# A change to a kernel

A Trainium2 kernel in raw Bass. Each change is traced through the code before it is run; then its result is given, and at the end why.

## The inputs

From the reference program:

~~~python
kernel_name = 'mk_decoder_preln_d2_seqx_r4_310a38'
~~~

The reference program's inputs, by name, type and shape:

~~~text
x: float32 [2, 1024, 256]
ctx_1024: float32 [2, 154, 256]
mask_SxS2_bk0: bool [1024, 154]
L0_attn_norm_g: float32 [256]
L0_attn_norm_b: float32 [256]
L0_attn_qw: float32 [256, 256]
L0_attn_kw: float32 [256, 256]
L0_attn_vw: float32 [256, 256]
L0_attn_ow: float32 [256, 256]
L0_attn_ob: float32 [256]
L0_attn_ffn_norm_g: float32 [256]
L0_attn_ffn_norm_b: float32 [256]
L0_attn_w1: float32 [512, 256]
L0_attn_b1: float32 [512]
L0_attn_w2: float32 [256, 512]
L0_attn_b2: float32 [256]
L0_xattn_w_q: float32 [256, 256]
L0_xattn_w_k: float32 [256, 256]
L0_xattn_w_v: float32 [256, 256]
L0_xattn_w_o: float32 [256, 256]
L0_ffn_rhs: float32 [256, 256]
L1_attn_Wq: float32 [256, 256]
L1_attn_Wk: float32 [256, 256]
L1_attn_Wv: float32 [256, 512]
L1_attn_Wg: float32 [256, 512]
L1_attn_gk_w1: float32 [256, 16]
L1_attn_gk_w2: float32 [16, 256]
L1_attn_gk_b: float32 [256]
L1_attn_Wo: float32 [512, 256]
L1_attn_rms_w: float32 [128]
L1_xattn_wq: float32 [256, 256]
L1_xattn_wk: float32 [256, 256]
L1_xattn_wv: float32 [256, 256]
L1_xattn_wo: float32 [256, 256]
L1_ffn_w1: float32 [1024, 256]
L1_ffn_conv_w: float32 [1024, 1, 3]
L1_ffn_conv_b: float32 [1024]
L1_ffn_w2: float32 [256, 1024]
~~~

## The kernel

This version passes the check below. Parts that the changes do not touch are left out, as marked.

~~~python
from contextlib import ExitStack
import math
import numpy as np
import concourse.bass as bass
from concourse import mybir
F32 = mybir.dt.float32
BF16 = mybir.dt.bfloat16
U8 = mybir.dt.uint8
ALU = mybir.AluOpType
ACT = mybir.ActivationFunctionType
AXX = mybir.AxisListType.X
P = 128
B, T, D = 2, 1024, 256
N = B * T
NT = N // P
BLK = 512
NB = N // BLK
SUB = BLK // P
KD = D // P
# ... lines 20 to 22 left out
PAIR = 2 * CTX
# ... lines 24 to 26 left out
LR = 16
FH = 1024
NC = FH // P
EPS = 1e-5
# ... lines 31 to 36 stand in the diff
    g = np.exp(np.linspace(math.log(1 / 32), math.log(1 / 512), H).astype(np.float32)).astype(np.float32)
    return (np.float32(1.0) - g).astype(np.float64)
def constants():
    c = {}
# ... lines 41 to 43 left out
    c["ident"] = np.eye(P)
    c["group_mean"] = (p[:, None] // 16 == p[None, :] // 16) / 16.0
    c["parity"] = np.stack([(p // DH) % 2 == 0, (p // DH) % 2 == 1], 1)
    even = (dim_head % 2 == 0)
    c["col_parity"] = np.broadcast_to(np.stack([even, ~even]).reshape(1, 2 * D), (P, 2 * D))
# ... lines 49 to 55 left out
    c["decay"] = dm.reshape(P, -1)
    c["k_decay"] = g[dim_head][None, :] ** (P - 1 - p)[:, None]
    qd = np.stack([g[dim_head[kk * P:(kk + 1) * P]][:, None] ** (p + 1)[None, :] for kk in range(2)], 1)
    c["q_decay"] = (qd / math.sqrt(DH)).reshape(P, -1)
# ... lines 60 to 68 left out
    at = 0
# ... lines 70 to 85 left out
class Chain:
    def __init__(self, eng, sem):
        self.eng, self.sem, self.base, self.n, self.off = eng, sem, 0, 0, 0
    def begin(self, i, per):
        self.per, self.n, self.off = per, 0, i * per
# ... lines 91 to 94 left out
    def end(self, trips=1):
        assert self.n == self.per, (self.n, self.per)
        self.base += self.per * trips
        self.n, self.off = 0, 0
# ... lines 99 to 113 left out
def normalise(nc, R, dve, i, xn, last_sem):
    for s in range(SUB):
        ins = nc.vector.tensor_scalar(
            xn[:, s * D:(s + 1) * D], R.x[:, tokens(i, s)],
            R.mv[:, bass.ds(i * (2 * SUB) + 2 * s, 1)], R.rstd[:, bass.ds(i * SUB + s, 1)],
            ALU.subtract, ALU.mult)
    ins.then_inc(last_sem, 1)
def turn(nc, ps, xn, ident, last_sem, bank0=0):
    for k in range(KD):
        for s in range(SUB):
            ins = nc.tensor.transpose(ps[:, bank0 + k, s * P:(s + 1) * P],
                                      xn[:, s * D + k * P:s * D + (k + 1) * P], ident)
    ins.then_inc(last_sem, 1)
def carried(eng, sem):
    eng.sem_inc(sem, 1)
def block_stats(nc, R, chain, carrier, i):
    carried(chain.eng, carrier)
    for s in range(SUB):
        ins = nc.vector.bn_stats(R.st[:, 6 * s:6 * s + 6], R.x[:, tokens(i, s)])
    chain.link(ins)
    carried(chain.eng, carrier)
    for s in range(SUB):
        ins = nc.vector.bn_aggr(R.st_mv[:, 2 * s:2 * s + 2], R.st[:, 6 * s:6 * s + 6])
    chain.link(ins)
    chain.link(nc.vector.tensor_scalar(R.mv[:, bass.ds(i * (2 * SUB), 2 * SUB)], R.st_mv[:, :], 1.0, None, ALU.mult))
def rstd_stage(nc, R, name, loaded=False):
    R.sem.next_stage()
    with ExitStack() as ctx:
        var_ready = R.sem(f"{name}_var_ready")
        own = R.sem(f"{name}_own")
        rstd_done = R.sem(f"{name}_rstd_done")
        block = ctx.enter_context(nc.Block())
        @block.vector
# ... lines 147 to 152 stand in the diff
            dve.wait_ge(own, 1 + ONE)
            nc.vector.reciprocal(R.rv[:, :], R.rv[:, :]).then_inc(var_ready, 1)
        @block.scalar
        def _(act):
            act.wait_ge(var_ready, 1 + ONE)
            nc.scalar.activation(R.rstd[:, :], R.rv[:, :], ACT.Sqrt).then_inc(rstd_done, 1)
def load_stage(nc, R, A):
    R.sem.next_stage()
    with ExitStack() as ctx:
        own = R.sem("load_own")
        shift_rows = ctx.enter_context(nc.sbuf_tensor("shift_rows", [16, 4 * PAIR], F32))
        carrier = R.sem("load_carrier")
        block = ctx.enter_context(nc.Block())
        @block.gpsimd
        def _(pool):
            pool.wait_ge(R.s_c, FIRST_DMAS)
            nc.gpsimd.tensor_copy(R.ident_b[:, :], R.t["ident"][:, :])
# ... lines 170 to 191 stand in the diff
        def sem(n):
            return (R.sem(f"{name}_{n}"))
        def sb(n, w):
            return ctx.enter_context(nc.sbuf_tensor(f"{name}_{n}", [P, w], F32))
# ... lines 196 to 198 left out
        ps = ctx.enter_context(nc.psum_tensor(f"{name}_ps", [P, 512], F32))
        block = ctx.enter_context(nc.Block())
        v = lambda t: t[:, :].rearrange("p (q c) -> p q c", c=2)
        @block.vector
        def _(dve):
            chain = Chain(dve, own)
            chain.begin(0, 15)
# ... lines 206 to 230 left out
        def _(pe):
            pe.wait_ge(moments_ready, 1 + ONE)
            nc.tensor.matmul(ps[:, 0:8], R.t["group_mean"][:, :], gin[:, :], start=True, stop=True).then_inc(groups_ready, 1)
        @block.scalar
# ... lines 235 to 241 stand in the diff
            return (R.sem(f"ch_{n}"))
        xn_ready, y_saved, turned, xt_saved, own, carrier = (sem(n) for n in ("xn_ready", "y_saved", "turned", "xt_saved", "own", "carrier"))
# ... lines 244 to 260 stand in the diff
            with pool.Fori(0, NB) as i:
                pool.wait_ge(xn_ready, i + 1 + ONE)
                nc.gpsimd.tensor_tensor(
                    R.y[:, tokens(i, 0, SUB)].rearrange("p (s d) -> p s d", d=D),
                    xn[:, :].rearrange("p (s d) -> p s d", d=D),
                    R.t["ob"][:, :].unsqueeze(1).to_broadcast([P, SUB, D]), ALU.add).then_inc(y_saved, 1)
        @block.tensor
        def _(pe):
# ... lines 269 to 283 stand in the diff
RET_TAIL = "Y3 T3 B".split()
def retention_stage(nc, R):
    R.sem.next_stage()
    with ExitStack() as ctx:
        def sem(n):
            return (R.sem(f"ret_{n}"))
        def sb(n, w):
            return ctx.enter_context(nc.sbuf_tensor(f"ret_{n}", [P, w], F32))
        (xg_ready, q_ready, qk_ready, q_saved, k_saved, qd_ready, qn_ready, qroot_ready, kv_ready, ktok_saved, kroot_ready, v_ready,
         s_ready, a_ready, o_ready, o_saved, su_ready, state_ready, y_ready, y_made, yt_ready, yt_saved, y_kept, upd_own, own, rk_own, rq_own, carrier) = (
            sem(n) for n in "xg_ready q_ready qk_ready q_saved k_saved qd_ready qn_ready qroot_ready kv_ready ktok_saved kroot_ready v_ready "
            "s_ready a_ready o_ready o_saved su_ready state_ready y_ready y_made yt_ready yt_saved y_kept upd_own own rk_own rq_own carrier".split())
# ... lines 296 to 304 left out
        ps = ctx.enter_context(nc.psum_tensor("ret_ps", [P, 8, 512], F32))
        KV, Y, O, U = 4, 5, 6, 7
        W = R.t
        block = ctx.enter_context(nc.Block())
        less = lambda c: max(c - 1, 0) if isinstance(c, int) else c - 1
        def schedule(eng):
            for st in RET_HEAD:
                yield st[0], 0, 0, 0
            with eng.Fori(0, NB - 1) as i:
# ... lines 314 to 316 left out
                    yield st[0], s, ii, ii * SUB + s
            for st in RET_CHUNKS + RET_TAIL:
                s = int(st[1:] or 0)
# ... lines 320 to 326 stand in the diff
            for st, s, i, c in schedule(dve):
                b = s % 2
                if st == "X":
                    dve.wait_ge(kv_ready, i * SUB + ONE)
                    for k in range(KD):
                        ins = nc.vector.tensor_scalar(
                            xg[:, k * BLK:(k + 1) * BLK], R.xt[:, bass.ds(i * BLK + k * N, BLK)],
                            R.g_scale[:, bass.ds(i + k * 4, 1)], R.g_shift[:, bass.ds(i + k * 4, 1)], ALU.mult, ALU.add)
                    ins.then_inc(xg_ready, 1)
                    dve.wait_ge(state_ready, i * (SUB + 1) + ONE)
                    nc.vector.tensor_scalar(state[:, :], state[:, :], W["keep"][:, bass.ds(i, 1)], None, ALU.mult).then_inc(state_ready, 1)
                elif st == "J":
                    dve.wait_ge(qk_ready, i + 1 + ONE)
                    for par in range(2):
                        ins = nc.vector.tensor_scalar(kp[par][:, :].rearrange("p (k n) -> p k n", k=KD), ps[:, 2:4, :],
                                                      W["parity"][:, par:par + 1], None, ALU.mult)
# ... lines 343 to 349 left out
                elif st == "K":
# ... lines 351 to 359 left out
                        nc.vector.scalar_tensor_tensor(vp[b][par][:, :], vps, rk[:, 0:1], W["col_parity"][:, par * D:(par + 1) * D], ALU.mult, ALU.mult)
                    nc.vector.scalar_tensor_tensor(vd[b][:, :], vps, rk[:, 0:1], W["k_decay"][:, :], ALU.mult, ALU.mult).then_inc(v_ready, 1)
                elif st == "S":
                    dve.wait_ge(s_ready, c + 1 + ONE)
                    dve.wait_ge(o_ready, c + ONE)
                    for grp in range(4):
                        nc.vector.tensor_tensor(a[:, grp * 512:(grp + 1) * 512], ps[:, grp, :],
                                                W["decay"][:, grp * 512:(grp + 1) * 512], ALU.mult).then_inc(a_ready, 1)
                elif st == "O":
                    dve.wait_ge(su_ready, c + 1 + ONE)
                    dve.wait_ge(state_ready, c + i + 1 + ONE)
                    nc.vector.tensor_tensor(
                        upd[:, :].rearrange("p (k n) -> p k n", k=KD), ps[:, U, 0:D].rearrange("p (k n) -> p k n", k=KD),
                        W["same_head"][:, :].unsqueeze(1).to_broadcast([P, KD, P]), ALU.mult).then_inc(upd_own, 1)
                    dve.wait_ge(upd_own, c + 1 + ONE)
                    for k in range(KD):
                        ins = nc.vector.scalar_tensor_tensor(
                            state[:, k * P:(k + 1) * P], state[:, k * P:(k + 1) * P], W["chunk_decay"][:, k:k + 1],
# ... lines 378 to 387 left out
                elif st == "B":
                    dve.wait_ge(yt_saved, i * SUB + SUB + ONE)
                    carried(dve, carrier)
                    for k in range(KD):
                        ins = nc.vector.bn_stats(R.cst[:, bass.ds(i * 6 + k * 24, 6)], R.xt[:, bass.ds(i * BLK + k * N, BLK)])
# ... lines 393 to 399 stand in the diff
                    pool.wait_ge(o_ready, i * SUB + ONE)
                    for k in range(KD):
                        ins = nc.gpsimd.tensor_tensor(
                            qd[:, k * BLK:(k + 1) * BLK].rearrange("p (s n) -> p s n", n=P), qt[:, k * BLK:(k + 1) * BLK].rearrange("p (s n) -> p s n", n=P),
                            W["q_decay"][:, k * P:(k + 1) * P].unsqueeze(1).to_broadcast([P, SUB, P]), ALU.mult)
                    ins.then_inc(qd_ready, 1)
                elif st == "Y":
                    pool.wait_ge(y_made, c + 1 + ONE)
# ... lines 408 to 414 stand in the diff
                    pe.wait_ge(xg_ready, i + 1 + ONE)
                    pe.wait_ge(a_ready, i * SUB * 4 + ONE)
                    for n, w in enumerate(("qw", "kw")):
# ... lines 418 to 430 left out
                elif st == "K":
                    pe.wait_ge(ktok_saved, c + ONE)
                    pe.wait_ge(v_ready, c + ONE)
                    for k in range(KD):
                        ins = nc.tensor.matmul(ps[:, KV, :], xg[:, k * BLK + s * P:k * BLK + (s + 1) * P],
                                               W["kvw"][:, k * 512:(k + 1) * 512], start=(k == 0), stop=(k == KD - 1))
# ... lines 437 to 481 left out
                        ins = nc.tensor.matmul(ps[:, Y, 0:D], ot[:, kk * P:(kk + 1) * P], W["ow"][:, kk * D:(kk + 1) * D],
                                               start=(kk == 0), stop=(kk == KD - 1))
# ... lines 484 to 487 left out
                        ins = nc.tensor.transpose(ps[:, Y, k * P:(k + 1) * P], ynew[:, k * P:(k + 1) * P], W["ident"][:, :])
                    ins.then_inc(yt_ready, 1)
        @block.scalar
        def _(act):
            for st, s, i, c in schedule(act):
# ... lines 493 to 510 left out
                elif st == "A":
                    act.wait_ge(o_ready, c + 1 + ONE)
                    act.wait_ge(y_ready, c + ONE)
                    nc.scalar.activation(ot[:, :], ps[:, O, 0:D], ACT.Copy).then_inc(o_saved, 1)
                elif st == "T":
                    act.wait_ge(yt_ready, c + 1 + ONE)
                    for k in range(KD):
                        ins = nc.scalar.activation(R.xt[:, bass.ds(i * BLK + k * N + s * P, P)], ps[:, Y, k * P:(k + 1) * P], ACT.Copy)
                    ins.then_inc(yt_saved, 1)
FFN_STEPS = "H1 V0 H0 V1".split()
def ffn_stage(nc, R):
    R.sem.next_stage()
    with ExitStack() as ctx:
        def sem(n):
            return (R.sem(f"ffn_{n}"))
        def sb(n, w):
            return ctx.enter_context(nc.sbuf_tensor(f"ffn_{n}", [P, w], F32))
        xg_ready, h_ready, act_ready, out_ready, xy_added, x_done, own, carrier = (
            sem(n) for n in "xg_ready h_ready act_ready out_ready xy_added x_done own carrier".split())
        HB = BLK // 2
        xg, hs = ([sb(f"{n}{h}", w) for h in range(2)] for n, w in (("xg", KD * HB), ("hs", 4 * HB)))
        ps = ctx.enter_context(nc.psum_tensor("ffn_ps", [P, 8, 512], F32))
# ... lines 533 to 538 stand in the diff
                for st in FFN_STEPS:
                    h, ii = int(st[1]), i + 1 if st == "H0" else i
                    yield st[0], h, ii, ii * 2 + h
            for st in ("H1", "V0", "V1"):
                yield st[0], int(st[1]), NB - 1, (NB - 1) * 2 + int(st[1])
        @block.vector
        def _(dve):
# ... lines 546 to 552 stand in the diff
                            R.g_scale[:, bass.ds(i + k * 4, 1)], R.g_shift[:, bass.ds(i + k * 4, 1)], ALU.mult, ALU.add)
                    ins.then_inc(xg_ready, 1)
                else:
                    dve.wait_ge(out_ready, n + 1 + ONE)
                    dve.wait_ge(xy_added, i + 1 + ONE)
                    nc.vector.tensor_tensor(R.x[:, tokens(i, 2 * h, 2)], ps[:, OUT + h, :], R.x[:, tokens(i, 2 * h, 2)], ALU.add).then_inc(x_done, 1)
                    if h == 1:
                        dve.wait_ge(x_done, i * 2 + 2 + ONE)
                        chain.begin(i, 3)
                        block_stats(nc, R, chain, carrier, i)
        @block.gpsimd
        def _(pool):
            with pool.Fori(0, NB) as i:
                pool.wait_ge(xg_ready, i * 2 + 1 + ONE)
                nc.gpsimd.tensor_tensor(R.x[:, tokens(i, 0, SUB)], R.x[:, tokens(i, 0, SUB)], R.y[:, tokens(i, 0, SUB)],
                                        ALU.add).then_inc(xy_added, 1)
        @block.tensor
        def _(pe):
            for st, h, i, n in schedule(pe):
                if st == "H":
# ... lines 573 to 586 stand in the diff
                                                   W["w2"][:, m * D:(m + 1) * D], start=(m == 0), stop=(m == 3))
                    ins.then_inc(out_ready, 1)
        @block.scalar
        def _(act):
# ... lines 591 to 597 stand in the diff
                    ins.then_inc(act_ready, 1)
ROW0 = (0, MT[0], MT[0] + MT[1])
PROLOGUE = "X Q M0 M1 M2 M3 M4 M5 M6 M7 P".split()
UNITS = ("T0 T1 Q N0 T2 N1 M0 T3 N2 M1 T4 N3 M2 T5 M3 O W0 T6 M4 T7 M5 T8 M6 T9 M7 W1 T10 T11 F P W2".split(),
         "X T0 T1 N0 T2 N1 Q T3 N2 M0 T4 N3 M1 T5 M2 W0 T6 M3 T7 M4 T8 M5 T9 M6 W1 T10 M7 T11 F P W2".split())
EPILOGUE = "N0 N1 N2 N3 O".split()
def xattn_stage(nc, R, layer):
    zero_mask = layer == 0
    L = f"xa{layer}_"
    R.sem.next_stage()
    with ExitStack() as ctx:
        def sem(n):
            return (R.sem(L + n))
        def sb(n, w, dt=F32):
            return ctx.enter_context(nc.sbuf_tensor(L + n, [P, w], dt))
        (xn_ready, turned, xt_saved, c_copied, q_ready, q_saved, k_ready, k_saved, v_ready, v_saved,
         sc_ready, sc_copied, zero_found, sc_made, max_made, parts_ready, mt_ready, mt_saved, s_ready, nz_ready, t_ready,
         e_ready, w_ready, od_ready, o_saved, out_ready, x_done, mask_ready, mask_own, parts_own, o_own, tail_own,
         carrier, pool_carrier) = (
            sem(n) for n in "xn_ready turned xt_saved c_copied q_ready q_saved k_ready k_saved v_ready v_saved "
            "sc_ready sc_copied zero_found sc_made max_made parts_ready mt_ready mt_saved s_ready nz_ready t_ready "
            "e_ready w_ready od_ready o_saved out_ready x_done mask_ready mask_own parts_own o_own tail_own "
            "carrier pool_carrier".split())
        xn, xt, cs = sb("xn", SUB * D), sb("xt", KD * BLK), sb("cs", KD * PAIR)
# ... lines 622 to 631 left out
        ps = ctx.enter_context(nc.psum_tensor(L + "ps", [P, 8, 512], F32))
# ... lines 633 to 638 left out
        block = ctx.enter_context(nc.Block())
# ... lines 640 to 664 left out
        def _(dve):
            shifts, quotients, tail = Chain(dve, parts_own), Chain(dve, o_own), Chain(dve, tail_own)
            def maximum(u, m):
# ... lines 668 to 673 left out
                at = (m // 2) * 8 + (m % 2) * 4
                nc.vector.tensor_reduce(mx[:, at:at + 4].rearrange("p (g a) -> p g a", a=2), src, AXX, ALU.max).then_inc(max_made, 1)
            for st, n, i, kk, u in schedule(dve):
                if st == "X":
                    dve.wait_ge(turned, i + ONE)
# ... lines 679 to 717 left out
                elif st in ("T", "F") and zero_mask:
# ... lines 719 to 724 left out
                    for t in [n - 2] if st == "T" and n >= 2 else [10, 11] if st == "F" else []:
                        wd, part = MT[t // 4], slice((t % 4) * BLK, (t % 4 + 1) * BLK)
# ... lines 727 to 729 left out
                elif st == "N":
                    c = slice(n * P, (n + 1) * P)
                    dve.wait_ge(od_ready, u * 3 + 3 + ONE)
                    dve.wait_ge(o_saved, u * 4 + n + ONE)
                    dve.wait_ge(out_ready, i + ONE)
                    quotients.begin(u * 4 + n, 2 if zero_mask else 1)
# ... lines 736 to 741 left out
                elif st == "O":
                    dve.wait_ge(out_ready, i + 1 + ONE)
                    tail.begin(i, 4)
                    tail.link(nc.vector.tensor_tensor(
                        R.x[:, tokens(i, 0, SUB)].rearrange("p (b n) -> p b n", b=2), ps[:, OD:OD + 2, :],
                        R.x[:, tokens(i, 0, SUB)].rearrange("p (b n) -> p b n", b=2), ALU.add))
                    dve.sem_inc(x_done, 1)
# ... lines 749 to 755 stand in the diff
                    nc.gpsimd.tensor_copy(cs[:, :], W["ctx"][:, bass.ds(i * (KD * PAIR), KD * PAIR)]).then_inc(c_copied, 1)
                    if not zero_mask:
                        pool.wait_ge(mask_ready, i + ONE)
                        nc.gpsimd.tensor_copy(mf[:, :], W["mask"][:, bass.ds(i * (SUB * CTX), SUB * CTX)]).then_inc(mask_own, 1)
                        pool.wait_ge(mask_own, i * 2 + 1 + ONE)
                        carried(pool, pool_carrier)
                        nc.gpsimd.tensor_scalar(mf[:, :], mf[:, :], -1.0, BIG, ALU.add, ALU.mult).then_inc(mask_own, 1)
                        pool.wait_ge(mask_own, i * 2 + 2 + ONE)
                        nc.gpsimd.tensor_copy(
                            mb[:, bass.ds(i * (SUB * PAIR), SUB * PAIR)].rearrange("p (s a k) -> p s a k", s=SUB, a=2),
                            mf[:, :].rearrange("p (s k) -> p s k", k=CTX).unsqueeze(2).to_broadcast([P, SUB, 2, CTX])).then_inc(mask_ready, 1)
                elif st == "M" and zero_mask:
                    pool.wait_ge(zero_found, u * 8 + n + 1 + ONE)
                    nc.gpsimd.tensor_tensor(sc_pen[n % 3][:, :], sc_sb[n % 3][:, :], sc_pen[n % 3][:, :], ALU.add).then_inc(sc_made, 1)
        @block.tensor
        def _(pe):
            for st, n, i, kk, u in schedule(pe):
# ... lines 773 to 784 left out
                elif st == "Q":
                    pe.wait_ge(xt_saved, i + 1 + ONE)
# ... lines 787 to 840 left out
                elif st == "W":
                    pe.wait_ge(weights_ready, u * 12 + 4 * n + 4 + ONE)
                    if n == 0:
                        pe.wait_ge(o_saved, u * 4 + ONE)
                        if kk == 0:
                            pe.wait_ge(x_done, i + ONE)
# ... lines 847 to 852 left out
                elif st == "O":
# ... lines 854 to 858 left out
                    ins.then_inc(out_ready, 1)
        @block.scalar
        def _(act):
            for st, n, i, kk, u in schedule(act):
                if st == "X":
                    act.wait_ge(turned, i + 1 + ONE)
                    act.wait_ge(q_ready, i * 2 + ONE)
                    nc.scalar.activation(xt[:, :].rearrange("p (k n) -> p k n", k=KD), ps[:, 5:7, :], ACT.Copy).then_inc(xt_saved, 1)
                elif st == "Q":
                    act.wait_ge(q_ready, u + 1 + ONE)
                    nc.scalar.activation(qt[kk][:, :], ps[:, Q_B, :], ACT.Copy, scale=0.25).then_inc(q_saved, 1)
                elif st == "M" and zero_mask:
                    act.wait_ge(sc_ready, u * 8 + n + 1 + ONE)
                    act.wait_ge(sc_made, u * 8 + max(n - 2, 0) + ONE)
                    nc.scalar.activation(sc_sb[n % 3][:, :].rearrange("p (g k) -> p g k", g=2), ps[:, 5:7, 0:PAIR], ACT.Copy).then_inc(sc_copied, 1)
                elif st == "P":
                    act.wait_ge(mt_ready, u + 1 + ONE)
                    nc.scalar.activation(mt[0:16, :], ps[0:16, Q_B, 0:256].bitcast(BF16), ACT.Copy).then_inc(mt_saved, 1)
                elif st == "T" and n > 0 or st == "F":
                    t = n - 1 if st == "T" else 11
                    wd, part = MT[t // 4], slice((t % 4) * BLK, (t % 4 + 1) * BLK)
                    act.wait_ge(t_ready, u * 12 + t + 1 + ONE)
                    if zero_mask:
                        act.wait_ge(w_ready, u * 12 + max(t - 3, 0) + ONE)
                        to = e
                    else:
                        act.wait_ge(od_ready, u * 3 + (1 if t >= 8 else 0) + ONE)
                        to = w[(kk + t // 4) % 2]
                    nc.scalar.activation(to[0:wd, part], ps[0:wd, t % 3, :], ACT.Exp).then_inc(e_ready, 1)
def int8_stage(nc, R):
    R.sem.next_stage()
    with ExitStack() as ctx:
        def sem(n):
            return (R.sem(f"i8_{n}"))
        def sb(n, w, dt=F32):
            return ctx.enter_context(nc.sbuf_tensor(f"i8_{n}", [P, w], dt))
        (rs_ready, rs_row_ready, wq_ready, xq_ready, turned, xt_saved, out_ready, x_done, own, round_own, tail_own, carrier) = (
            sem(n) for n in "rs_ready rs_row_ready wq_ready xq_ready turned xt_saved out_ready x_done own round_own tail_own carrier".split())
        wmax, wrow, wf, wq = sb("wmax", KD), sb("wrow", D), sb("wf", KD * D), sb("wq", KD * D, BF16)
        winv = sb("winv", D)
        xn, am, ri, ls = sb("xn", SUB * D), sb("am", SUB), sb("ri", SUB), sb("ls", NT)
        xq, xt, sc = sb("xq", SUB * D, BF16), sb("xt", KD * BLK, BF16), sb("sc", SUB * D)
        ps = ctx.enter_context(nc.psum_tensor("i8_ps", [P, 8, 512], F32))
        W = R.t
        block = ctx.enter_context(nc.Block())
        xtp = [ps[:, k, 0:256].bitcast(BF16) for k in range(KD)]
        @block.vector
        def _(dve):
# ... lines 907 to 924 left out
            def rounded(i):
# ... lines 926 to 936 left out
                dve.wait_ge(turned, i + ONE)
# ... lines 938 to 940 left out
                nc.vector.tensor_scalar(xq[:, :], xn[:, :], -MAGIC, None, ALU.add).then_inc(xq_ready, 1)
            def scaled(i):
                tail.begin(i, 5)
                dve.wait_ge(out_ready, i + 1 + ONE)
# ... lines 945 to 948 left out
                dve.sem_inc(x_done, 1)
# ... lines 950 to 957 left out
        def _(pe):
            pe.wait_ge(rs_ready, 1 + ONE)
            for k in range(KD):
                ins = nc.tensor.matmul(ps[:, 2, k * P:(k + 1) * P], wmax[:, k:k + 1].to_broadcast([P, P]), W["ident"][:, :], start=True, stop=True)
            ins.then_inc(rs_row_ready, 1)
            def turns(i):
                pe.wait_ge(xq_ready, i + 1 + ONE)
                pe.wait_ge(xt_saved, i + ONE)
                for k in range(KD):
                    for s in range(SUB):
                        ins = nc.tensor.transpose(xtp[k][:, s * P:(s + 1) * P], xq[:, s * D + k * P:s * D + (k + 1) * P], R.ident_b[:, :])
                ins.then_inc(turned, 1)
            def products(i):
                pe.wait_ge(xt_saved, i + 1 + ONE)
                pe.wait_ge(x_done, i + ONE)
                for s in range(SUB):
                    for k in range(KD):
                        ins = nc.tensor.matmul(ps[:, 4 + s, 0:D], xt[:, k * BLK + s * P:k * BLK + (s + 1) * P], wq[:, k * D:(k + 1) * D],
                                               start=(k == 0), stop=(k == KD - 1))
                ins.then_inc(out_ready, 1)
            pe.wait_ge(wq_ready, 1 + ONE)
            with pe.Fori(0, NB) as i:
                turns(i)
                products(i)
        @block.scalar
        def _(act):
            with act.Fori(0, NB) as i:
                act.wait_ge(turned, i + 1 + ONE)
                act.wait_ge(out_ready, i + ONE)
                for k in range(KD):
                    ins = nc.scalar.activation(xt[:, k * BLK:(k + 1) * BLK], xtp[k], ACT.Copy)
                ins.then_inc(xt_saved, 1)
# ... lines 990 to 993 left out
def gla_stage(nc, R):
    R.sem.next_stage()
    with ExitStack() as ctx:
        def sem(n):
            return (R.sem(f"gla_{n}"))
        def sb(n, w, dt=F32):
            return ctx.enter_context(nc.sbuf_tensor(f"gla_{n}", [P, w], dt))
        (xn_ready, turned, xt_saved, q_mm, q_saved, k_mm, k_saved, g1_mm, g1_saved, gl_mm, z_ready, zneg_ready,
         e_ready, l_ready, g_ready, gate_mm, gate_e, gate_ready, sums_mm, c_ready, eq_ready, q1_ready, kt_mm,
         es_ready, kd_ready, v_mm, v_saved, scores_mm, a_ready, sst_ready, su_mm, state_done, o_mm, og_ready, sq_ready,
         log_ready, rr_ready, on_ready, ot_mm, ot_saved, out_mm, x_done, own, carrier) = (
            sem(n) for n in "xn_ready turned xt_saved q_mm q_saved k_mm k_saved g1_mm g1_saved gl_mm z_ready zneg_ready "
# ... lines 1006 to 1008 left out
        xn, xt, qt, kt = sb("xn", SUB * D), sb("xt", KD * BLK), sb("qt", KD * BLK), sb("kt", KD * BLK)
# ... lines 1010 to 1015 left out
        ps = ctx.enter_context(nc.psum_tensor("gla_ps", [P, 8, 512], F32))
        W = R.t
        block = ctx.enter_context(nc.Block())
# ... lines 1019 to 1036 left out
        def _(dve):
# ... lines 1038 to 1043 left out
            for st, s, i, c in schedule(dve):
                b = s % 2
                if st == "X":
                    dve.wait_ge(turned, i + ONE)
# ... lines 1048 to 1076 left out
                elif st == "M":
                    dve.wait_ge(state_done, c + i + ONE)
                    if s == 0:
                        nc.vector.tensor_scalar(state[:, :], state[:, :], W["keep"][:, bass.ds(i, 1)], None, ALU.mult).then_inc(state_done, 1)
# ... lines 1081 to 1107 left out
                elif st == "w":
                    dve.wait_ge(out_mm, i * 2 + s + 1 + ONE)
                    nc.vector.tensor_tensor(R.x[:, tokens(i, 2 * s, 2)], ps[:, 3, :], R.x[:, tokens(i, 2 * s, 2)], ALU.add).then_inc(x_done, 1)
                elif st == "S":
                    dve.wait_ge(x_done, i * 2 + 2 + ONE)
# ... lines 1113 to 1115 left out
        def _(pool):
            with pool.Fori(0, NB) as i:
                pool.wait_ge(gate_e, i + 1 + ONE)
                nc.gpsimd.tensor_tensor(gate[:, :].rearrange("p (s n) -> p s n", s=SUB), gate[:, :].rearrange("p (s n) -> p s n", s=SUB),
                                        W["rms_w"][:, :].unsqueeze(1).to_broadcast([P, SUB, 512]), ALU.mult).then_inc(gate_ready, 1)
        @block.tensor
        def _(pe):
            def project(bank, w, xs, signal):
# ... lines 1124 to 1127 left out
                ins.then_inc(signal, 1)
            for st, s, i, c in schedule(pe):
# ... lines 1130 to 1135 left out
                elif st == "1":
                    pe.wait_ge(xt_saved, i + 1 + ONE)
# ... lines 1138 to 1205 left out
                elif st == "t":
                    pe.wait_ge(on_ready, i * 2 + s + 1 + ONE)
                    pe.wait_ge(ot_saved, i * 2 + s + ONE)
                    pe.wait_ge(gate_e, (i + 1 if isinstance(i, int) else i + 2) + ONE)
                    for t, bank in enumerate((7, 4)):
                        for h in range(GH):
                            at = (2 * s + t) * 512 + h * P
                            ins = nc.tensor.transpose(ps[:, bank, h * P:(h + 1) * P], og[:, at:at + P], W["ident"][:, :])
                    ins.then_inc(ot_mm, 1)
                elif st == "w":
                    pe.wait_ge(ot_saved, i * 2 + s + 1 + ONE)
                    pe.wait_ge(x_done, i * 2 + s + ONE)
# ... lines 1218 to 1223 left out
        def _(act):
            for st, s, i, c in schedule(act):
                b = s % 2
                if st == "X":
                    act.wait_ge(turned, i + 1 + ONE)
                    act.wait_ge(v_mm, i * SUB + ONE)
                    nc.scalar.activation(xt[:, :].rearrange("p (k n) -> p k n", k=KD), ps[:, 0:2, :], ACT.Copy).then_inc(xt_saved, 1)
                elif st == "1":
                    act.wait_ge(g1_mm, i + 1 + ONE)
                    act.wait_ge(gl_mm, i + ONE)
                    nc.scalar.activation(g1[0:LR, :], ps[0:LR, 2, :], ACT.Copy).then_inc(g1_saved, 1)
                elif st == "Q":
                    act.wait_ge(q_mm, i + 1 + ONE)
                    act.wait_ge(q1_ready, i * SUB + ONE)
                    nc.scalar.activation(qt[:, :].rearrange("p (k n) -> p k n", k=KD), ps[:, 4:6, :], ACT.Copy).then_inc(q_saved, 1)
# ... lines 1239 to 1241 left out
                elif st == "K":
                    act.wait_ge(k_mm, i + 1 + ONE)
                    nc.scalar.activation(kt[:, 0:BLK], ps[:, 2, :], ACT.Copy)
                    nc.scalar.activation(kt[:, BLK:2 * BLK], ps[:, 6, :], ACT.Copy).then_inc(k_saved, 1)
# ... lines 1246 to 1260 left out
                elif st == "P":
# ... lines 1262 to 1276 left out
                    nc.scalar.activation(v[b][:, :], ps[:, 2, :], ACT.Copy).then_inc(v_saved, 1)
# ... lines 1278 to 1286 left out
                elif st == "t":
# ... lines 1288 to 1290 left out
                    nc.scalar.activation(ot[:, 512:1024], ps[:, 4, :], ACT.Copy).then_inc(ot_saved, 1)
BN_STEPS = "h0 h1 H0 h2 H1 h3 H2 h4 H3 h5 H4 h6 H5 h7 H6 H7 R0 R1 Q0 R2 Q1 V0 R3 Q2 V1 Q3 V2 V3".split()
def bitnet_stage(nc, R):
    R.sem.next_stage()
    with ExitStack() as ctx:
        def sem(n):
            return (R.sem(f"bn_{n}"))
        def sb(n, w, dt=F32):
            return ctx.enter_context(nc.sbuf_tensor(f"bn_{n}", [P, w], dt))
        (sums_own, sums_ready, mean_ready, inv_ready, xn_own, xq_ready, turned, xt_saved, sr_ready, own, h_mm, hs_ready, t0_ready,
         tap_ready, conv_ready, f_ready, tr_mm, r_own, r_ready, q_ready, qt_mm, qt_saved, out_mm, x_done) = (
            sem(n) for n in "sums_own sums_ready mean_ready inv_ready xn_own xq_ready turned xt_saved sr_ready own h_mm hs_ready t0_ready "
# ... lines 1303 to 1306 left out
        ps = ctx.enter_context(nc.psum_tensor("bn_ps", [P, 8, 512], F32))
        W = R.t
        ws, wm, winv = sb("ws", 2), sb("wm", 2), sb("winv", 2)
        with ExitStack() as ctx1:
            def sb1(n, w, dt=F32):
                return ctx1.enter_context(nc.sbuf_tensor(f"bn_{n}", [P, w], dt))
            junk = sb1("junk", KD * FH)
            xn, xq, am, sc, ri = sb1("xn", SUB * D), sb1("xq", SUB * D, BF16), sb1("am", SUB), sb1("sc", SUB), sb1("ri", SUB)
# ... lines 1315 to 1321 left out
            with nc.Block() as block:
                @block.vector
                def _(dve):
                    chain = Chain(dve, xn_own)
                    with dve.Fori(0, NB) as i:
# ... lines 1327 to 1335 left out
                        dve.wait_ge(turned, i + ONE)
# ... lines 1337 to 1342 left out
                        nc.vector.tensor_scalar(xq[:, :], xn[:, :], -MAGIC, None, ALU.add).then_inc(xq_ready, 1)
# ... lines 1344 to 1356 left out
                def _(pe):
                    pe.wait_ge(sums_ready, 1 + ONE)
                    nc.tensor.matmul(ps[:, 7, 0:2], W["ones"][:, :], ws[:, :], start=True, stop=True).then_inc(mean_ready, 1)
                    with pe.Fori(0, NB) as i:
                        pe.wait_ge(xq_ready, i + 1 + ONE)
                        pe.wait_ge(xt_saved, i + ONE)
                        for k in range(KD):
                            for s in range(SUB):
                                ins = nc.tensor.transpose(ps[:, k, 0:256].bitcast(BF16)[:, s * P:(s + 1) * P], xq[:, s * D + k * P:s * D + (k + 1) * P],
                                                          R.ident_b[:, :])
                        ins.then_inc(turned, 1)
                        for s in range(SUB):
                            ins = nc.tensor.matmul(ps[:, 2, s * P:(s + 1) * P], sc[:, s:s + 1].to_broadcast([P, P]), W["ident"][:, :], start=True, stop=True)
                        ins.then_inc(sr_ready, 1)
                @block.scalar
                def _(act):
                    nc.scalar.activation(junk[:, :], W["bw1"][:, :], ACT.Abs, accum_out=ws[:, 0:1]).then_inc(sums_own, 1)
                    act.wait_ge(sums_own, 1 + ONE)
                    nc.scalar.activation(junk[:, :], W["bw2"][:, :], ACT.Abs, accum_out=ws[:, 1:2]).then_inc(sums_ready, 1)
                    with act.Fori(0, NB) as i:
                        act.wait_ge(turned, i + 1 + ONE)
                        for k in range(KD):
                            nc.scalar.activation(xq_t[:, bass.ds(i * BLK + k * HX + 1, BLK)], ps[:, k, 0:256].bitcast(BF16), ACT.Copy)
                        act.wait_ge(sr_ready, i + 1 + ONE)
                        nc.scalar.activation(srow[:, bass.ds(i * BLK + 1, BLK)], ps[:, 2, :], ACT.Copy).then_inc(xt_saved, 1)
# ... lines 1382 to 1386 left out
        with nc.Block() as block:
# ... lines 1388 to 1393 left out
            def _(dve):
                for st, c, i, n, used in schedule(dve):
# ... lines 1396 to 1415 left out
                    elif st == "R":
# ... lines 1417 to 1420 left out
                        dve.wait_ge(x_done, i * SUB + ONE)
# ... lines 1422 to 1433 left out
                    elif st == "V":
                        dve.wait_ge(out_mm, n + 1 + ONE)
                        nc.vector.scalar_tensor_tensor(R.x[:, tokens(i, c)], ps[:, OUT, 0:D], os[:, c:c + 1], R.x[:, tokens(i, c)],
                                                       ALU.mult, ALU.add).then_inc(x_done, 1)
            @block.tensor
            def _(pe):
                for st, c, i, n, used in schedule(pe):
# ... lines 1441 to 1468 left out
                    elif st == "V":
                        pe.wait_ge(qt_saved, n + 1 + ONE)
                        pe.wait_ge(x_done, n + ONE)
# ... lines 1472 to 1475 left out
            def _(act):
                for st, c, i, n, used in schedule(act):
                    b = c % 2
                    if st == "h":
                        act.wait_ge(hs_ready, n + 1 + ONE)
                        act.wait_ge(conv_ready, used + ONE)
                        nc.scalar.activation(t0[b][:, :], hs[b][:, 0:BLK], ACT.Identity, scale=W["conv_w"][:, 3 * c:3 * c + 1],
                                             bias=W["conv_b"][:, c:c + 1]).then_inc(t0_ready, 1)
                    elif st == "H":
                        act.wait_ge(conv_ready, n + 1 + ONE)
                        nc.scalar.activation(f[:, c * BLK:(c + 1) * BLK], f[:, c * BLK:(c + 1) * BLK], ACT.Silu).then_inc(f_ready, 1)
                    elif st == "Q":
                        act.wait_ge(qt_mm, n + 1 + ONE)
                        act.wait_ge(out_mm, used + ONE)
                        nc.scalar.activation(hqt[b][:, :], ps[:, QT, :].bitcast(BF16), ACT.Copy).then_inc(qt_saved, 1)
def store_stage(nc, R, out):
    R.sem.next_stage()
    with ExitStack() as ctx:
        stored = R.sem("stored")
        block = ctx.enter_context(nc.Block())
        @block.sync
        def _(sp):
            sp.dma_start(out.rearrange("b (t p) d -> p (b t) d", p=P),
                         R.x[:, :].rearrange("p (t d) -> p t d", d=D)).then_inc(stored, 16)
            sp.wait_ge(stored, 16 + ONE)
def program(nc, A, out, stages=99, only=None):
    R = Space()
    with ExitStack() as ctx:
        def sb(n, w, dt=F32):
            return ctx.enter_context(nc.sbuf_tensor(n, [P, w], dt))
        R.x, R.mv, R.rv, R.rstd = sb("x_res", NT * D), sb("mv", 2 * NT), sb("rv", NT), sb("rstd", NT)
        R.st, R.st_mv = sb("st", 6 * SUB), sb("st_mv", 2 * SUB)
        R.order = [n for n in A if n not in ("x", "shift_rows")]
        R.t = {n: sb(f"w_{n}", A[n].shape[1], A[n].dtype) for n in R.order}
# ... lines 1510 to 1519 stand in the diff
                def sb2(n, w, dt=F32):
# ... lines 1521 to 1527 stand in the diff
                ffn_stage(nc, R)
        later = (lambda: xattn_stage(nc, R, 0), lambda: int8_stage(nc, R), lambda: gla_stage(nc, R),
                 lambda: xattn_stage(nc, R, 1), lambda: bitnet_stage(nc, R))
# ... lines 1531 to 1537 stand in the diff
    k = max(w.shape[0] // P, 1)
    return np.ascontiguousarray(w.reshape(k, -1, w.shape[1]).transpose(1, 0, 2).reshape(-1, k * w.shape[1]))
def cols(v):
    return np.ascontiguousarray(v.reshape(-1, P).T)
def bcast(v):
    return np.ascontiguousarray(np.broadcast_to(v[None, :], (P, v.shape[0])))
def layout(inp):
# ... lines 1545 to 1547 left out
    a["ident"], a["group_mean"] = f32.pop("ident"), f32.pop("group_mean")
    a["ob"] = bcast(n["L0_attn_ob"])
    a["gn1"] = np.concatenate([cols(n["L0_attn_norm_g"]), cols(n["L0_attn_norm_b"])], 1)
    a["gn2"] = np.concatenate([cols(n["L0_attn_ffn_norm_g"]), cols(n["L0_attn_ffn_norm_b"])], 1)
    a["qw"], a["kw"] = rows(n["L0_attn_qw"].T), rows(n["L0_attn_kw"].T)
    a["kvw"] = rows(np.concatenate([n["L0_attn_kw"].T, n["L0_attn_vw"].T], 1))
    a["ow"] = rows(n["L0_attn_ow"].T)
    a["b2"] = bcast(n["L0_attn_b2"])
    a["w1"], a["b1"], a["w2"] = rows(n["L0_attn_w1"].T), cols(n["L0_attn_b1"]), rows(n["L0_attn_w2"].T)
# ... lines 1557 to 1586 left out
~~~

## The check

Each version is built for the chip and then run in the instruction-level simulator with its race detector on. The run must end, and the outputs must be finite and agree with the reference within bounds. A version can fail by a data race, a semaphore race, a deadlock, NaN or inf, wrong values, a read of memory that it has not written, or a refusal by the build. The simulator fills memory that was never written with NaN and refuses most reads of bytes that still belong to an earlier tile.

## Change 1, to the kernel above

~~~diff
--- before.py
+++ after.py
@@ -31,6 +31,8 @@
 MAGIC = 12582912.0
 BIG = 1e30
 FIRST = ("shift_rows", "ident", "group_mean", "ob", "gn1")
+SECOND = ("kvw", "qw", "kw", "ow", "parity", "col_parity", "decay", "k_decay", "q_decay", "chunk_decay", "same_head", "keep",
+          "b2", "gn2", "w1", "b1", "w2")
 FIRST_DMAS = 16 * len(FIRST)
 ONE = 1
 def gammas():
@@ -147,6 +149,7 @@
         def _(dve):
             if loaded:
                 dve.wait_ge(R.s_w, R.all_w)
+                dve.wait_ge(R.s_r, R.all_r)
                 dve.wait_ge(R.s_c, FIRST_DMAS)
             nc.vector.tensor_scalar(R.rv[:, :], R.mv[:, :].rearrange("p (t c) -> p t c", c=2)[:, :, 1],
                                     EPS, None, ALU.add).then_inc(own, 1)
@@ -170,22 +173,25 @@
             nc.gpsimd.tensor_copy(R.shift_rows[0:16, :], shift_rows[:, :])
         @block.sync
         def _(sp):
-            sp.dma_start(R.x[:, :].rearrange("p (t d) -> p t d", d=D),
-                         A["x"].rearrange("b (t p) d -> p (b t) d", p=P)).then_inc(R.s_x, 16)
+            for b in range(B):
+                sp.dma_start(R.x[:, b * (NT // B) * D:(b + 1) * (NT // B) * D].rearrange("p (t d) -> p t d", d=D),
+                             A["x"][b, :, :].rearrange("(t p) d -> p t d", p=P)).then_inc(R.s_x[b], 16)
             sp.dma_start(shift_rows[:, :], A["shift_rows"]).then_inc(R.s_c, 16)
             for n in FIRST[1:]:
                 sp.dma_start(R.t[n][:, :], A[n]).then_inc(R.s_c, 16)
-            for n in R.order:
-                if n not in FIRST:
-                    sp.dma_start(R.t[n][0:A[n].shape[0], :], A[n]).then_inc(R.s_w, 16)
         @block.vector
         def _(dve):
-            dve.wait_ge(R.s_x, 16)
             chain = Chain(dve, own)
-            with dve.Fori(0, NB) as i:
-                chain.begin(i, 3)
-                block_stats(nc, R, chain, carrier, i)
-                chain.end(NB)
+            for b in range(B):
+                dve.wait_ge(R.s_x[b], 16)
+                with dve.Fori(0, NB // B) as i:
+                    chain.begin(i, 3)
+                    block_stats(nc, R, chain, carrier, i + b * (NB // B))
+                    chain.end(NB // B)
+def load_rest(nc, R, A, sp):
+    for names, signal in ((R.second, R.s_r), (R.third, R.s_w)):
+        for n in names:
+            sp.dma_start(R.t[n][0:A[n].shape[0], :], A[n]).then_inc(signal, 16)
 def affine_stage(nc, R, name, gn):
     R.sem.next_stage()
     with ExitStack() as ctx:
@@ -235,7 +241,7 @@
         def _(act):
             act.wait_ge(var_ready, 1 + ONE)
             nc.scalar.activation(gr[:, :], tmp[:, :], ACT.Sqrt).then_inc(rstd_ready, 1)
-def to_channels_stage(nc, R):
+def to_channels_stage(nc, R, A):
     R.sem.next_stage()
     with ExitStack() as ctx:
         def sem(n):
@@ -244,17 +250,26 @@
         xn = ctx.enter_context(nc.sbuf_tensor("ch_xn", [P, SUB * D], F32))
         ps = ctx.enter_context(nc.psum_tensor("ch_ps", [P, 2, 512], F32))
         block = ctx.enter_context(nc.Block())
+        @block.sync
+        def _(sp):
+            load_rest(nc, R, A, sp)
         @block.vector
         def _(dve):
-            with dve.Fori(0, NB) as i:
-                dve.wait_ge(turned, i + ONE)
+            def normal(i):
+                dve.wait_ge(turned, i * 2 + ONE)
                 dve.wait_ge(y_saved, i + ONE)
                 normalise(nc, R, dve, i, xn, xn_ready)
-                dve.wait_ge(xt_saved, i + 1 + ONE)
+            def channel_stats(i):
+                dve.wait_ge(xt_saved, i * 2 + 2 + ONE)
                 carried(dve, carrier)
                 for k in range(KD):
                     ins = nc.vector.bn_stats(R.cst[:, bass.ds(i * 6 + k * 24, 6)], R.xt[:, bass.ds(i * BLK + k * N, BLK)])
                 ins.then_inc(own, 1)
+            normal(0)
+            with dve.Fori(0, NB - 1) as i:
+                normal(i + 1)
+                channel_stats(i)
+            channel_stats(NB - 1)
         @block.gpsimd
         def _(pool):
             pool.wait_ge(R.s_c, FIRST_DMAS)
@@ -269,15 +284,17 @@
             pe.wait_ge(R.s_c, FIRST_DMAS)
             with pe.Fori(0, NB) as i:
                 pe.wait_ge(xn_ready, i + 1 + ONE)
-                pe.wait_ge(xt_saved, i + ONE)
-                turn(nc, ps, xn, R.t["ident"][:, :], turned)
+                for k in range(KD):
+                    pe.wait_ge(xt_saved, i * 2 + ONE)
+                    for s in range(SUB):
+                        ins = nc.tensor.transpose(ps[:, k, s * P:(s + 1) * P], xn[:, s * D + k * P:s * D + (k + 1) * P], R.t["ident"][:, :])
+                    ins.then_inc(turned, 1)
         @block.scalar
         def _(act):
             with act.Fori(0, NB) as i:
-                act.wait_ge(turned, i + 1 + ONE)
                 for k in range(KD):
-                    ins = nc.scalar.activation(R.xt[:, bass.ds(i * BLK + k * N, BLK)], ps[:, k, :], ACT.Copy)
-                ins.then_inc(xt_saved, 1)
+                    act.wait_ge(turned, i * 2 + k + 1 + ONE)
+                    nc.scalar.activation(R.xt[:, bass.ds(i * BLK + k * N, BLK)], ps[:, k, :], ACT.Copy).then_inc(xt_saved, 1)
 RET_HEAD = "X J R K0".split()
 RET_CHUNKS = "S0 O0 K1 A0 S1 Y0 O1 K2 T0 A1 S2 Y1 O2 K3 T1 A2 S3 Y2 O3 T2 A3".split()
 RET_TURN = "X J Y3 T3 R K0 B".split()
@@ -320,7 +337,7 @@
                 yield st[0], s, NB - 1, (NB - 1) * SUB + s
         @block.vector
         def _(dve):
-            dve.wait_ge(R.s_w, R.all_w)
+            dve.wait_ge(R.s_r, R.all_r)
             nc.vector.memset(ones[:, :], 1.0)
             nc.vector.memset(state[:, :], 0.0).then_inc(own, 1)
             dve.wait_ge(own, 1 + ONE)
@@ -393,7 +410,7 @@
                     ins.then_inc(own, 1)
         @block.gpsimd
         def _(pool):
-            pool.wait_ge(R.s_w, R.all_w)
+            pool.wait_ge(R.s_r, R.all_r)
             for st, s, i, c in schedule(pool):
                 if st == "J":
                     pool.wait_ge(q_saved, i + 1 + ONE)
@@ -408,7 +425,7 @@
                     nc.gpsimd.tensor_tensor(R.y[:, tokens(i, s)], ynew[:, :], W["b2"][:, :], ALU.add).then_inc(y_kept, 1)
         @block.tensor
         def _(pe):
-            pe.wait_ge(R.s_w, R.all_w)
+            pe.wait_ge(R.s_r, R.all_r)
             for st, s, i, c in schedule(pe):
                 b = s % 2
                 if st == "J":
@@ -533,6 +550,7 @@
         OUT = 4
         W = R.t
         block = ctx.enter_context(nc.Block())
+        before = lambda n: max(n - 1, 0) if isinstance(n, int) else n - 1
         def schedule(eng):
             yield "H", 0, 0, 0
             with eng.Fori(0, NB - 1) as i:
@@ -546,7 +564,7 @@
             chain = Chain(dve, own)
             for st, h, i, n in schedule(dve):
                 if st == "H":
-                    dve.wait_ge(h_ready, n + ONE)
+                    dve.wait_ge(h_ready, before(n) + ONE)
                     for k in range(KD):
                         ins = nc.vector.tensor_scalar(
                             xg[h][:, k * HB:(k + 1) * HB], R.xt[:, bass.ds(i * BLK + k * N + h * HB, HB)],
@@ -573,14 +591,14 @@
                     pe.wait_ge(xg_ready, n + 1 + ONE)
                     for m in range(4):
                         if m == 0:
-                            pe.wait_ge(act_ready, n + ONE)
+                            pe.wait_ge(act_ready, before(n) + ONE)
                         for k in range(KD):
                             ins = nc.tensor.matmul(ps[:, 2 * h + m // 2, (m % 2) * HB:(m % 2 + 1) * HB], W["w1"][:, k * F1 + m * P:k * F1 + (m + 1) * P],
                                                    xg[h][:, k * HB:(k + 1) * HB], start=(k == 0), stop=(k == KD - 1))
                     ins.then_inc(h_ready, 1)
                 else:
                     pe.wait_ge(act_ready, n + 1 + ONE)
-                    pe.wait_ge(x_done, n + ONE)
+                    pe.wait_ge(x_done, before(n) + ONE)
                     for s in range(2):
                         for m in range(4):
                             ins = nc.tensor.matmul(ps[:, OUT + h, s * D:(s + 1) * D], hs[h][:, m * HB + s * P:m * HB + (s + 1) * P],
@@ -591,7 +609,7 @@
             for st, h, i, n in schedule(act):
                 if st == "H":
                     act.wait_ge(h_ready, n + 1 + ONE)
-                    act.wait_ge(out_ready, (n - 1 if h else n) + ONE)
+                    act.wait_ge(out_ready, before(n) + ONE)
                     for m in range(4):
                         ins = nc.scalar.activation(hs[h][:, m * HB:(m + 1) * HB], ps[:, 2 * h + m // 2, (m % 2) * HB:(m % 2 + 1) * HB],
                                                    ACT.Silu, bias=W["b1"][:, m:m + 1])
@@ -749,7 +767,6 @@
                     block_stats(nc, R, tail, carrier, i)
         @block.gpsimd
         def _(pool):
-            pool.wait_ge(R.s_w, R.all_w)
             for st, n, i, kk, u in schedule(pool):
                 if st == "X":
                     pool.wait_ge(v_ready, i * 2 + ONE)
@@ -1510,10 +1527,16 @@
         R.eps = R.t["eps"]
         R.ident_b, R.shift_rows = sb("ident_b", P, BF16), sb("shift_rows_b", 4 * PAIR, BF16)
         R.sem = Semaphores(nc)
-        R.s_x, R.s_c, R.s_w = (ctx.enter_context(nc.semaphore(n)) for n in ("x_loaded", "first_loaded", "weights_loaded"))
-        R.all_w = 16 * (len(R.order) - len(FIRST) + 1)
+        R.s_x = [ctx.enter_context(nc.semaphore(f"x{b}_loaded")) for b in range(B)]
+        R.s_c, R.s_r, R.s_w = (ctx.enter_context(nc.semaphore(n)) for n in ("first_loaded", "layer0_loaded", "weights_loaded"))
+        R.second = [n for n in R.order if n in SECOND]
+        R.third = [n for n in R.order if n not in FIRST and n not in SECOND]
+        R.all_r, R.all_w = 16 * len(R.second), 16 * len(R.third)
         load_stage(nc, R, A)
-        rstd_stage(nc, R, "ln0", only is not None)
+        alone = only is not None and only > 0
+        if alone:
+            load_rest(nc, R, A, nc.sync)
+        rstd_stage(nc, R, "ln0", alone)
         wanted = lambda n: n == only if only is not None else n < stages
         if wanted(0):
             with ExitStack() as ctx2:
@@ -1521,7 +1544,7 @@
                     return ctx2.enter_context(nc.sbuf_tensor(n, [P, w], dt))
                 R.y, R.xt, R.cst = sb2("y_res", NT * D), sb2("xt", KD * N), sb2("cst", 48)
                 R.g_scale, R.g_shift = sb2("g_scale", 8), sb2("g_shift", 8)
-                to_channels_stage(nc, R)
+                to_channels_stage(nc, R, A)
                 affine_stage(nc, R, "gn1", R.t["gn1"])
                 retention_stage(nc, R)
                 affine_stage(nc, R, "gn2", R.t["gn2"])
@@ -1531,7 +1554,7 @@
         for n, stage in enumerate(later, 1):
             if wanted(n):
                 if n != only:
-                    rstd_stage(nc, R, f"ln{n}")
+                    rstd_stage(nc, R, f"ln{n}", n == 1)
                 stage()
         store_stage(nc, R, out)
 def rows(w):
~~~

### Trace

1. The hunks in order:
   - `SECOND`, 17 weight names.
   - `rstd_stage` with `loaded`: adds a wait on `R.s_r`.
   - `load_stage`: x in two DMAs on `R.s_x[0]` and `R.s_x[1]`; the weight DMAs leave; the statistics loop splits in two.
   - `load_rest`: new, `R.s_r` for `R.second`, `R.s_w` for `R.third`.
   - `to_channels_stage`: sync issues `load_rest`; DVE is pipelined by one block; `turned` and `xt_saved` count two per block (PSUM banks 0, 1).
   - `retention_stage`: DVE, Pool and PE wait on `R.s_r` instead of `R.s_w`.
   - `ffn_stage`: `before(n)` loosens four waits (xg, PSUM banks 0-5, hs).
   - `xattn_stage`: the Pool wait on `R.s_w` goes.
   - `program`: semaphores, totals, `alone`, `load_rest` when alone, `rstd_stage(..., n == 1)`.

2. Load stage. With B=2, NT=16, D=256, half b fills columns b*2048 to (b+1)*2048, as t runs 8 by 256. Source `A["x"][b, :, :]` rearranged gives [128, 8, 256], which matches. Does each statistics trip read only its landed half? For b=0, `i` is 0, 1 and blocks 0, 1 cover token tiles 0-7, which is half 0. For b=1, `i + 2` gives blocks 2, 3, tiles 8-15. Each follows `dve.wait_ge(R.s_x[b], 16)`, a full increment on a semaphore of its own, which the Trainium skill's DMA page asks for. The chain: `begin(i, 3)` sets off 0 and 3, `end(2)` adds 6 to the base, so the second loop spans links 6-11: 12 in all, as with four trips before. Closed.

3. `shift_rows` and FIRST. Five DMAs on `R.s_c` give 80 = `FIRST_DMAS`; Pool waits for that before its copy, so the scratch tile is not freed with a DMA in flight. The FIRST tiles are read in to_channels by Pool and PE after their own `R.s_c` waits. Unchanged.

4. Weight totals. `R.all_r` is 16 times `len(R.second)` and `R.all_w` 16 times `len(R.third)`, from the same lists that `load_rest` walks, so waits are for the whole sum and no intermediate value is trusted. The destination tiles are allocated in `program`, outside every stage, so DMAs that outlive the to_channels block land in live memory.

5. Who reads a weight before its wait? Affine gn1 runs before retention; in the passing code nothing had waited on `R.s_w` by then, so it lives on FIRST names, `group_mean` and `gn1`. Retention's printed names are keep, parity, col_parity, k_decay, decay, same_head, chunk_decay, q_decay, b2, qw, kw, kvw, ow and ident: all in SECOND or FIRST. ScalarE has no wait of its own, but its printed steps depend on PE semaphores. Some retention lines are left out; whether one reads a third-group name such as `eps` cannot be seen.

6. Third group. The first consumer is xattn 0. `rstd_stage(nc, R, "ln1", True)` has DVE wait on `R.s_w`, `R.s_r` and `R.s_c` before its first instruction, and its ScalarE work follows through `var_ready`. Can Pool in xattn read `W["ctx"]` early, with its own wait removed? Its block comes after the rstd block; the passing version already let PE and DVE of xattn lean on a wait made in an earlier stage's block, and stages are ordered at block ends. Covered for Pool too. In the default run `only` is None, `alone` is False, and ln0 needs only mv.

7. to_channels, first trips. ONE shifts every count by one, so counts are given without it. DVE `normal(0)` waits turned>=0, y_saved>=0 and writes xn; xn_ready=1. PE trip 0: k=0 waits xt_saved>=0, fills bank 0, turned=1; k=1 again needs 0, fills bank 1, turned=2. ACT waits turned>=1 and copies bank 0, xt_saved=1; then turned>=2 and bank 1, xt_saved=2. DVE's loop trip 0, `normal(1)`, waits turned>=2 (all eight transposes have read xn) and y_saved>=1 (Pool has read it). Then `channel_stats(0)` waits xt_saved>=2.

8. Can PE overwrite a bank ACT still reads? Trip 1 waits xt_saved>=2 for both k, so both copies of trip 0 are done. During trip 0 ACT may read bank 0 while PE writes bank 1; `ps[:, k, :]` is 512 fp32, one 2 KiB bank, and the skill's PSUM page finds different banks clean. Middle: `normal(2)` waits turned>=4. Last: loop i=2 runs `normal(3)` with turned>=6, then stats 2; the tail `channel_stats(3)` waits xt_saved>=8, reached by ACT's eighth copy. Apart from the ONE, each semaphore has one producing engine. The cycle question: `normal(i+1)` needs only trip i of PE and Pool, which need only `normal(i)`; `channel_stats` blocks nobody upstream. No deadlock.

9. FFN order. H runs n=0, then 1, 2, 3 up to 7; V runs 0 to 7, h = n%2. xg[h], hs[h], banks 2h and 2h+1, and bank 4+h all alternate. The user to clear before use n is n-2, and count n-1 means uses 0..n-2 are done. `before(n)` is n-1.
   - DVE writes xg[h] after h_ready>=n-1: PE's H n-2 has read it.
   - PE writes banks 2h, 2h+1 after act_ready>=n-1: ACT's n-2 has read them.
   - ACT writes hs[h] after out_ready>=n-1: PE's V n-2 has read it.
   - PE writes bank 4+h after x_done>=n-1: DVE's V n-2 has read it.
   
   Middle, n=4: each needs 3, meaning uses 0, 1, 2; use 2 has the same parity. Last, n=7: needs 6, covering use 5.

10. Register form: V0 in the loop gives n = 2i, so `before(n) + ONE` at i=0 is 0, always satisfied and never negative in sum. Int n=0 takes `max(-1, 0)`. `less` in retention has the same form.

11. Does the looser FFN pacing open a same-bank meeting? PE H n writes banks 2h, 2h+1 while ACT may read H n-1 in the other pair; PE V n writes bank 4+h while DVE reads bank 4+(1-h). Disjoint. R.x: Pool adds y for block i, and DVE's V waits `xy_added, i + 1` before touching it; `block_stats` waits x_done>=2i+2. Looser waits cannot add a cycle.

12. Weighing. No fault follows from the printed lines. The riskiest new access is the overlap of buffers in the FFN, closed by parity against n-1; next is xattn's read of third-group weights, closed by `rstd_stage(nc, R, f"ln{n}", n == 1)`. What remains is an unseen third-group name inside retention. The forecast is a pass.

Verdict before the run: it passes the check (chance of passing: 85 in 100).

### Result

The version passed the check.

## Why change 1 passed

A near version failed with a semaphore race:

~~~text
SemaphoreRace: DVE (I-80) waits for semaphore $100 x_loaded >= 16, which can be met by SP (I-59) (incremented it to 16) and also by SP (I-62) (incremented it to 64): on hardware the wait may pass after either.
~~~

From that version to this one:

~~~diff
--- before.py
+++ after.py
@@ -174,8 +174,7 @@
         @block.sync
         def _(sp):
-            for i in range(NB):
-                at = slice((i % (NB // B)) * BLK, (i % (NB // B) + 1) * BLK)
-                sp.dma_start(R.x[:, i * SUB * D:(i + 1) * SUB * D].rearrange("p (t d) -> p t d", d=D),
-                             A["x"][i // (NB // B), at, :].rearrange("(t p) d -> p t d", p=P)).then_inc(R.s_x, 16)
+            for b in range(B):
+                sp.dma_start(R.x[:, b * (NT // B) * D:(b + 1) * (NT // B) * D].rearrange("p (t d) -> p t d", d=D),
+                             A["x"][b, :, :].rearrange("(t p) d -> p t d", p=P)).then_inc(R.s_x[b], 16)
             sp.dma_start(shift_rows[:, :], A["shift_rows"]).then_inc(R.s_c, 16)
             for n in FIRST[1:]:
@@ -184,9 +183,10 @@
         def _(dve):
             chain = Chain(dve, own)
-            with dve.Fori(0, NB) as i:
-                dve.wait_ge(R.s_x, i * 16 + 16)
-                chain.begin(i, 3)
-                block_stats(nc, R, chain, carrier, i)
-                chain.end(NB)
+            for b in range(B):
+                dve.wait_ge(R.s_x[b], 16)
+                with dve.Fori(0, NB // B) as i:
+                    chain.begin(i, 3)
+                    block_stats(nc, R, chain, carrier, i + b * (NB // B))
+                    chain.end(NB // B)
 def load_rest(nc, R, A, sp):
     for names, signal in ((R.second, R.s_r), (R.third, R.s_w)):
@@ -1528,5 +1528,6 @@
         R.ident_b, R.shift_rows = sb("ident_b", P, BF16), sb("shift_rows_b", 4 * PAIR, BF16)
         R.sem = Semaphores(nc)
-        R.s_x, R.s_c, R.s_r, R.s_w = (ctx.enter_context(nc.semaphore(n)) for n in ("x_loaded", "first_loaded", "layer0_loaded", "weights_loaded"))
+        R.s_x = [ctx.enter_context(nc.semaphore(f"x{b}_loaded")) for b in range(B)]
+        R.s_c, R.s_r, R.s_w = (ctx.enter_context(nc.semaphore(n)) for n in ("first_loaded", "layer0_loaded", "weights_loaded"))
         R.second = [n for n in R.order if n in SECOND]
         R.third = [n for n in R.order if n not in FIRST and n not in SECOND]
~~~

The likeliest break is the split of the x load. The base version had one DMA on `R.s_x` and one `dve.wait_ge(R.s_x, 16)`. Several loads invite partial counts on one semaphore.

The near version did that: its loop issued four DMAs, each `.then_inc(R.s_x, 16)`, and DVE waited `i * 16 + 16`. The message says the wait for 16 on `x_loaded` can be met by SP (I-59), which brought it to 16, and by SP (I-62), which brought it to 64. So a count of 16 does not name the DMA that landed. The message supplies the rule. The Trainium skill's DMA page agrees: completion is not FIFO per issuing engine, and with two DMAs in flight on one semaphore a wait can pass before the first has fully landed. Stale x on a chip is likely there, not run.

This version closes it with `.then_inc(R.s_x[b], 16)`, `dve.wait_ge(R.s_x[b], 16)` and one semaphore per half, `f"x{b}_loaded"`. Each semaphore gets one DMA, and the wait takes its full count. Blocks 0 and 1 read only half 0; `i + b * (NB // B)` sends b=1 to blocks 2 and 3. Where DMAs still share a semaphore (`R.s_c`, `R.s_r`, `R.s_w`), the printed waits ask for the total, such as 80 for `FIRST_DMAS`.

The trace in hindsight. Step 2 decided it: a full increment on a semaphore of its own, and each loop reading only its landed half. Step 4 closes the same risk for the weights.

Step 8 is false twice. Trip i of PE does not "need only `normal(i)`": it also waits `xt_saved, i * 2`, ACT's copies of trip i-1. And "`channel_stats` blocks nobody upstream" is wrong: DVE runs `channel_stats(i)` before `normal(i + 2)`, so it holds back later trips. No cycle follows, since it waits `i * 2 + 2`, the copies of trip i.

Step 5 left open an unseen third-group name in retention. Step 6 rested partly on the earlier code's reliance on block ends. The run reported no fault in either, in the simulator.

To carry over. When one DMA load is split into several, check whether any wait asks for a partial count of a semaphore that several DMAs in flight increment; a semaphore per awaited piece, or a wait for the whole total, keeps it sound.
